# A change to a kernel

A Trainium2 kernel in raw Bass. Each change is traced through the code before it is run; then its result is given, and at the end why.

## The inputs

From the reference program:

~~~python
kernel_name = 'mk_prb_d1_jaxref_r8_880fde'
_drawn_inputs = setup_inputs
def setup_inputs(seed: int=0):
    np.random.seed(seed)
    _w = jnp.asarray
    def _L0_attn_setup():
        import jax, jax.numpy as jnp
        import numpy as np
        N_HEADS = 16
        D_HEAD = 128
        D_MODEL = 256
        MAXLEN = 256
        key = jax.random.key(seed)
        ks = jax.random.split(key, 9)
        b, t = (2, 256)
        hd = N_HEADS * D_HEAD
        init = 0.02
        return {'x': jax.random.normal(ks[0], (b, t, D_MODEL), dtype=jnp.float32), 'Wq': jax.random.normal(ks[1], (D_MODEL, hd), dtype=jnp.float32) * init, 'bq': jnp.zeros((hd,), dtype=jnp.float32), 'Wk': jax.random.normal(ks[2], (D_MODEL, hd), dtype=jnp.float32) * init, 'bk': jnp.zeros((hd,), dtype=jnp.float32), 'Wv': jax.random.normal(ks[3], (D_MODEL, hd), dtype=jnp.float32) * init, 'bv': jnp.zeros((hd,), dtype=jnp.float32), 'Wo': jax.random.normal(ks[4], (hd, D_MODEL), dtype=jnp.float32) * init, 'bo': jnp.zeros((D_MODEL,), dtype=jnp.float32)}
    _L0_attn_in = _L0_attn_setup()
    def _L0_ffn_setup():
        import jax, jax.numpy as jnp
        import numpy as np
        TOPK = 6
        CAP = 128
        ROUTE_SCALE = 1.0
        key = jax.random.key(seed)
        k = jax.random.split(key, 6)
        B, T, C = (2, 256, 256)
        E, H, HS = (64, 32, 64)
        std = 0.01
        return {'x': jax.random.normal(k[0], (B, T, C), jnp.float32), 'w_gate': jax.random.normal(k[1], (C, E), jnp.float32) * std, 'w_shared_up': jax.random.normal(k[2], (C, 2 * HS), jnp.float32) * std, 'w_shared_down': jax.random.normal(k[3], (HS, C), jnp.float32) * std, 'w_up': jax.random.normal(k[4], (E, C, 2 * H), jnp.float32) * std, 'w_down': jax.random.normal(k[5], (E, H, C), jnp.float32) * std}
    _L0_ffn_in = _L0_ffn_setup()
    _d = {'L0_attn_x': _L0_attn_in['x'], 'L0_attn_Wq': _L0_attn_in['Wq'], 'L0_attn_bq': _L0_attn_in['bq'], 'L0_attn_Wk': _L0_attn_in['Wk'], 'L0_attn_bk': _L0_attn_in['bk'], 'L0_attn_Wv': _L0_attn_in['Wv'], 'L0_attn_bv': _L0_attn_in['bv'], 'L0_attn_Wo': _L0_attn_in['Wo'], 'L0_attn_bo': _L0_attn_in['bo'], 'L0_ffn_w_gate': _L0_ffn_in['w_gate'], 'L0_ffn_w_shared_up': _L0_ffn_in['w_shared_up'], 'L0_ffn_w_shared_down': _L0_ffn_in['w_shared_down'], 'L0_ffn_w_up': _L0_ffn_in['w_up'], 'L0_ffn_w_down': _L0_ffn_in['w_down']}
    _x0 = _d['L0_attn_x']
    _d['L0_attn_x'] = jax.random.normal(jax.random.fold_in(jax.random.key(seed), 1), (4, 1024, 256), dtype=_x0.dtype)
    del _x0
    return _d
def setup_inputs(seed=0):
    import zlib
    import numpy as np
    out = dict(_drawn_inputs(seed))
    spreads = {'L0_attn_bq': (0.0, 0.8),
     'L0_attn_bk': (0.0, 0.8),
     'L0_attn_bv': (0.0, 0.1),
     'L0_attn_bo': (0.0, 0.1)}
    factors = {'L0_attn_Wq': 8.0,
     'L0_attn_Wk': 8.0,
     'L0_ffn_w_gate': 8.0,
     'L0_ffn_w_shared_up': 8.0,
     'L0_ffn_w_shared_down': 8.0,
     'L0_ffn_w_up': 8.0,
     'L0_ffn_w_down': 8.0}
    for name, (base, spread) in spreads.items():
        noise = np.random.default_rng([zlib.crc32(name.encode()), seed]).standard_normal(out[name].shape)
        drawn = base * np.exp(spread * noise) if base else spread * noise
        out[name] = jnp.asarray(drawn.astype(out[name].dtype))
    for name, factor in factors.items():
        out[name] = (out[name] * factor).astype(out[name].dtype)
    return out
~~~

## The kernel

This version passes the check below. Parts that the changes do not touch are left out, as marked.

~~~python
from contextlib import ExitStack
import concourse.bass as bass
from concourse import mybir
F32 = mybir.dt.float32
BF16 = mybir.dt.bfloat16
F16 = mybir.dt.float16
RMAX = bass.bass_isa.ReduceOp.max
U32 = mybir.dt.uint32
ALU = mybir.AluOpType
ACT = mybir.ActivationFunctionType
AX = mybir.AxisListType
P = 128
TOPK = 6
# ... lines 14 to 20 left out
def causal_attention_with_moe(nc, x, Wq, bq, Wk, bk, Wv, bv, Wo, bo, w_gate, w_sup, w_sdown, w_up, w_down, out):
    B, T, C = x.shape
    HD = Wq.shape[1]
    D = 128
    H = HD // D
    SCALE = float(D) ** -0.5
    KC = C // P
    NT = B * T // P
    TB = T // P
    TPH = T // H
    E = w_gate.shape[1]
    HE = w_down.shape[1]
    HS = w_sdown.shape[0]
    G4 = 4
# ... lines 35 to 44 stand in the diff
    with ExitStack() as ctx:
        def sb(name, shape, dt=F32):
            return ctx.enter_context(nc.sbuf_tensor(name, shape, dt))
        def sem(name):
            return ctx.enter_context(nc.semaphore(name))
        ctx.enter_context(nc.allow_non_contiguous_dma("small bias columns and weight slices"))
        resid = sb("resid", [P, NT, C])
        cvec = sb("cvec", [P, C])
# ... lines 53 to 58 left out
        wo = sb("wo", [P, 2, H, C], F16)
# ... lines 60 to 62 left out
        logit_scale = sb("logit_scale", [P, 1])
# ... lines 64 to 70 stand in the diff
        tmp_a = sb("tmp_a", [P, NT])
        tmp_b = sb("tmp_b", [P, NT])
        rstd = sb("rstd", [P, NT])
        neg_mean = sb("neg_mean", [P, NT])
        one_col = sb("one_col", [P, 1])
        w_gs = sb("w_gs", [P, KC, E + 2 * HS])
        w_sd = sb("w_sd", [2 * HS, C])
        iota_e = sb("iota_e", [P, E])
# ... lines 79 to 83 left out
        zeros = pro.enter_context(nc.sbuf_tensor("zeros", [P, 6 * C], F32))
        bvB = pro.enter_context(nc.sbuf_tensor("bvB", [P, H, P], F32))
        def psb(name, shape, dt=F32):
            return pro.enter_context(nc.sbuf_tensor(name, shape, dt))
# ... lines 88 to 96 left out
        pro.close()
# ... lines 98 to 105 stand in the diff
        gexp = bsb("gexp", [P, 2, HS])
        z = bsb("z", [P, 2, E])
# ... lines 108 to 113 stand in the diff
        slots_e = bsb("slots_e", [P, 2, E])
        over = bsb("over", [P, 2, E])
# ... lines 116 to 126 stand in the diff
        ps_y = ctx.enter_context(nc.psum_tensor("ps_y", [P, 512], F32))
# ... lines 128 to 148 left out
        zero_stored = sem("zero_stored")
        xn_in = [sem(f"xn_in{n}") for n in range(2)]
# ... lines 151 to 160 left out
        top_step = sem("top_step")
        index_ready = sem("index_ready")
# ... lines 163 to 172 left out
        base_step = sem("base_step")
# ... lines 174 to 182 stand in the diff
        q_full = sem("q_full")
# ... lines 184 to 211 left out
        ex_in = [sem(f"ex_in{u}") for u in range(2)]
# ... lines 213 to 219 left out
        eh_step = sem("eh_step")
# ... lines 221 to 223 left out
        ed_done = sem("ed_done")
# ... lines 225 to 231 stand in the diff
        nmax = sb("nmax", [P, TB])
# ... lines 233 to 238 left out
        xn0 = pro.enter_context(nc.sbuf_tensor("xn0", [P, TB, C], F32))
        pro.close()
        stg = [t[:] for t in stg] + [resid[:, 2 * TB:, :].rearrange("p t c -> p (t c)")]
# ... lines 242 to 247 left out
        qT = tmp.enter_context(nc.sbuf_tensor("qT", [P, 2, 2, T], F16))
# ... lines 249 to 260 stand in the diff
        S_BANK = (0, 1, 2, 3, 0, 2, 0, 2)
        S_FREED = (-2, -2, -1, -1, 1, 3, 4, 5)
        P_AT = (0, 128, 384, 1152, 2048, 384, 1152, 2048)
        P_REUSE = (8, 8, 5, 5, 5, 3, 3, 3)
# ... lines 265 to 271 stand in the diff
        GATES = E + 2 * HS
# ... lines 273 to 275 left out
        def odd_part(i):
# ... lines 277 to 282 stand in the diff
            return i if j < 2 else 2 * i + (j > 4)
# ... lines 284 to 296 left out
        def _(sp):
            sp.dma_start(resid[:, 0:TB, :], x_v[:, 0:TB, :]).then_inc(x_in[0], 16)
# ... lines 299 to 303 left out
            sp.dma_start(cvec[:], bo.partition_broadcast(P)).then_inc(w_in, 16)
# ... lines 305 to 308 left out
            sp.dma_start(resid[:, TB:2 * TB, :], x_v[:, TB:2 * TB, :]).then_inc(x_in[1], 16)
            sp.wait_ge(xn0_ready, TB)
            sp.dma_start(xn_d, xn0[:]).then_inc(xn0_stored, 16)
# ... lines 312 to 318 stand in the diff
                    sp.wait_ge(xn0_stored, 16)
                    sp.wait_ge(zero_stored, 16 * (SLOTS // (4 * P) + 1))
# ... lines 321 to 327 stand in the diff
                    sp.dma_start(xnT_d[:, n, :, 2 * p * P:2 * (p + 1) * P], xnth[:, n, :, :]).then_inc(xt_stored, 16)
            def load_xT(b):
                sp.wait_ge(xt_stored, 32 * NC * b)
# ... lines 331 to 335 left out
            def transpose_probs(i, j):
                m = NC * i + j // 2
# ... lines 338 to 340 left out
                if j % 2 == 0 and m >= NC:
                    sp.wait_ge(o_done, m - NC + 1)
# ... lines 343 to 345 left out
            def store_out(b, lo, hi):
                sp.dma_start(out_v[:, b * TB + lo:b * TB + hi, :], resid[:, b * TB + lo:b * TB + hi, :]).then_inc(out_stored, 16)
            def attention(i0, i1):
                for i in range(i0, i1):
                    p = even_part(i)
                    if 0 <= p < NC:
                        load_rows(p)
# ... lines 353 to 359 stand in the diff
                            load_xT(i // H + 1)
                        transpose_probs(i, j)
                        if j == 5 and p >= NC:
                            store_columns(p)
            attention(0, SPLIT)
            for n in range(6):
                sp.wait_ge(scattered[n], 16 * TOPK * len(range(n, NT, 6)))
            sp.wait_ge(y_added, NC * SPLIT)
            rows_v = disp_d.rearrange("(g e p) c -> p g e c", e=EG, p=P)
            up_v = w_up.rearrange("e (k p) n -> p e k n", p=P)
            down_v = w_down.rearrange("(g e) h c -> (e h) g c", e=EG)
            def load_experts(g, first):
# ... lines 372 to 377 stand in the diff
                        sp.wait_ge(eu_done, 2 * g + u - 1)
                    for e in range(EG):
                        sp.dma_start(eup[:, u, e, :, :], up_v[:, bass.ds((2 * g + u) * EG + e, 1), :, :].rearrange("p a k n -> p (a k) n")).then_inc(eup_in[u], 16)
                for u in range(2):
                    if not first:
# ... lines 383 to 394 stand in the diff
        def _(pool):
            pool.memset(bias_rows[:], 0.0).then_inc(bias_zero, 1)
            pool.memset(zeros[:], 0.0).then_inc(const_ready, 1)
# ... lines 398 to 402 left out
            pool.memset(one_col[:], 1.0).then_inc(fill_ready, 1)
            pool.iota(iota_e[:], pattern=[[1, E]], base=0, channel_multiplier=0, allow_small_or_imprecise_dtypes=True).then_inc(fill_ready, 1)
# ... lines 405 to 422 left out
            def normalise(p, t):
                if t == 0:
# ... lines 425 to 431 stand in the diff
                    pool.wait_ge(chosen_ready, p + 1)
                    pool.tensor_tensor(half_mask[:], chosen[:, :, 0:3, :], chosen[:, :, 3:6, :], ALU.add).then_inc(mask_step, 1)
                elif n == 1:
                    pool.wait_ge(mask_step, 3 * p + 1)
                    pool.tensor_tensor(mask[:], half_mask[:, :, 0, :], half_mask[:, :, 1, :], ALU.add).then_inc(mask_step, 1)
                else:
                    pool.wait_ge(mask_step, 3 * p + 2)
                    pool.tensor_tensor(mask[:], mask[:], half_mask[:, :, 2, :], ALU.add).then_inc(mask_step, 1)
            def pick(p):
                pool.wait_ge(slot_step, 3 * p + 3)
                pool.tensor_tensor(picked[:], chosen[:], slots_e[:].unsqueeze(2).to_broadcast([P, 2, TOPK, E]), ALU.mult).then_inc(picked_ready, 1)
# ... lines 443 to 448 stand in the diff
                        pool.wait_ge(xn_in[t // 2 % 2], 16 * (t // 4 + 1))
                pool.indirect_dma_start(
# ... lines 451 to 462 stand in the diff
                        low_probs(i, j)
                        if even_part(i) >= NC and j in (2, 3):
                            normalise(even_part(i), j - 2)
                        if odd_part(i) >= 0 and j == 2:
                            add_chosen(odd_part(i), 0)
                        if odd_part(i) >= 0 and j == 3:
                            add_chosen(odd_part(i), 1)
                            add_chosen(odd_part(i), 2)
                        if not gathering and i >= 2 and j >= TB - TOPK:
                            scatter(i - 2, j - (TB - TOPK))
# ... lines 473 to 481 stand in the diff
        @block.tensor
        def _(pe):
# ... lines 484 to 498 left out
            def project_q(i, half, fresh=False):
# ... lines 500 to 510 left out
                if half == 0 and odd_part(i - 2) >= 0:
                    pe.wait_ge(bd_added, odd_part(i - 2) + 1)
# ... lines 513 to 710 left out
            def experts(g, first):
                for u in range(2):
                    n = 2 * g + u
                    pe.wait_ge(ex_in[u], 16 * (g + 1))
# ... lines 715 to 722 left out
                for u in range(2):
                    n = 2 * g + u
                    pe.wait_ge(eup_in[u], 16 * EG * (g + 1))
# ... lines 726 to 732 left out
                for u in range(2):
                    n = 2 * g + u
                    pe.wait_ge(eh_ready, n + 1)
                    pe.transpose(h_ps[u][:, 0:P], eh[:, u, :, :].rearrange("p e h -> p (e h)"), ident[:]).then_inc(eht_done, 1)
                for u in range(2):
# ... lines 738 to 740 left out
                    for e in range(EG):
                        mm = pe.matmul(out_ps[u][e], ehT[e * HE:(e + 1) * HE, u, :],
# ... lines 743 to 749 stand in the diff
            attention(SPLIT, B * H)
        @block.scalar
        def _(act):
            act.wait_ge(var_ready, 1)
            nc.scalar.activation(rstd[:, 0:TB], var[:, 0:TB], ACT.Sqrt).then_inc(std_ready, 1)
            for n in range(4):
                k, part = n % 2, n // 2
                act.wait_ge(xt0_done, n + 1)
                nc.scalar.copy(xT[:, 0, k, part * 512:(part + 1) * 512], ps_s[:, n // 2, n % 2 * 512:(n % 2 + 1) * 512]).then_inc(xt0_high, 1)
            def high_weights(n):
                act.wait_ge(wscale_step, 8 if n < 2 else 21)
                nc.scalar.activation((wq, wk, wv, wo)[n][:, 0, :, :].rearrange("p a b -> p (a b)"), stg[n],
                                     ACT.Copy, scale=scales[:, n:n + 1]).then_inc(whigh, 1)
# ... lines 763 to 768 left out
            def high_probs(i, j):
# ... lines 770 to 772 left out
                nc.scalar.copy(high_cols(j), prob_cols(j).rearrange("p (r k) -> p r k", k=P)).then_inc(p_high, 1)
            def high_k(i, half):
                act.wait_ge(k_done, 2 * i + half + 1)
                nc.scalar.activation(kT[:, i % 2, 0, half * 512:(half + 1) * 512], ps_t[:, half, :], ACT.Identity,
                                     bias=bkT[:, i % H:i % H + 1]).then_inc(k_high, 1)
# ... lines 778 to 784 left out
            def high_o(i, c):
# ... lines 786 to 789 left out
                nc.scalar.activation(oT[:, c % 2, 0, :], ps_o[:, 0:2 * P], ACT.Copy, scale=O_SHIFT).then_inc(o_high, 1)
            def copy_columns(p):
                act.wait_ge(bt_done, p + 1)
                if p:
                    act.wait_ge(bg_done, p)
                    act.wait_ge(slot_sum, p)
                nc.scalar.copy(xnt[:].rearrange("p k t -> p (k t)"), ps_t[:, 1, :]).then_inc(bt_copy, 1)
                if p >= NC:
                    if p > NC:
                        act.wait_ge(xt_stored, 32 * (p - NC))
                    nc.scalar.copy(xnth[:, 0, :, :].rearrange("p k t -> p (k t)"), ps_t[:, 1, :]).then_inc(bt_high, 1)
            def copy_gates(p):
                act.wait_ge(bg_done, p + 1)
                if p:
                    act.wait_ge(slot_sum, p)
                src = ps_t[:, 0, 0:2 * GATES].rearrange("p (t n) -> p t n", t=2)
                nc.scalar.copy(gy[:], src[:, :, E:]).then_inc(bg_copy, 1)
            def exp_gates(p):
# ... lines 808 to 810 left out
                nc.scalar.activation(gexp[:], gy[:, :, HS:], ACT.Exp, scale=-1.0).then_inc(bg_exp, 1)
            def exp_plus_one(p):
                act.wait_ge(bg_exp, 2 * p + 1)
                nc.scalar.activation(gexp[:], gexp[:], ACT.Identity, bias=one_col[:]).then_inc(bg_exp, 1)
            def copy_shared(p):
                act.wait_ge(bh_done, p + 1)
# ... lines 817 to 822 stand in the diff
                high_k(i0, 0)
                for i in range(i0, i1):
                    old, more = i > i0, i < i1 - 1
                    swap = turn(i, more)
                    if odd_part(i) >= 0:
                        copy_gates(odd_part(i))
# ... lines 829 to 834 left out
                    if i == 1:
                        act.wait_ge(wsplit[3], 1)
                        act.wait_ge(cvec_done, 1)
                        for b in range(2, B):
                            act.dma_start(resid[:, b * TB:(b + 1) * TB, :], x_v[:, b * TB:(b + 1) * TB, :]).then_inc(x_in[2], 16)
# ... lines 840 to 863 left out
                    if not swap:
                        high_v(i, 0)
# ... lines 866 to 872 stand in the diff
# ... lines 873 to 882 left out
                    if odd_part(i) >= 0:
                        copy_shared(odd_part(i))
                    high_probs(i, 5)
# ... lines 886 to 899 stand in the diff
                    act.wait_ge(et_done, n + 1)
                    nc.scalar.copy(exT[:, u, 0:2, :, :].rearrange("p e k s -> p (e k s)"), ps_s[:, u, 0:512]).then_inc(eta_ready, 1)
                for u in range(2):
                    n = 2 * g + u
                    act.wait_ge(eu_done, n + 1)
                    src = ps_t[:, u, 0:EG * 2 * HE].rearrange("p (e n) -> p e n", e=EG)[:, :, 0:HE]
                    nc.scalar.activation(eg[:, u, :, :], src, ACT.Exp, scale=-1.0).then_inc(eg_exp, 1)
                for u in range(2):
                    n = 2 * g + u
                    act.wait_ge(eht_done, n + 1)
                    nc.scalar.copy(ehT[:, u, :], (ps_o, ps_y)[u][:, 0:P]).then_inc(eht_ready, 1)
                for u in range(2):
                    n = 2 * g + u
                    act.wait_ge(ed_done, n + 1)
                    if not first:
                        act.wait_ge(eo_stored, 32 * g)
                    src = ps_t[:, :, 0:C] if u else ps_s[:, 0, :].rearrange("p (e c) -> p e c", e=2)[:, :, 0:C]
                    nc.scalar.copy(eo[:, u, 0:2, :], src).then_inc(eo_a, 1)
                for u in range(2):
# ... lines 919 to 921 left out
# ... lines 922 to 929 stand in the diff
# ... lines 930 to 935 left out
            def moments(n, cols):
                if n:
                    dve.wait_ge(ln_step, steps[0])
                if n == 0:
                    ln(V.tensor_tensor(mean[:, cols], me[:, cols], mo[:, cols], ALU.add))
# ... lines 941 to 950 left out
                elif n == 6:
                    V.tensor_scalar(var[:, cols], tmp_b[:, cols], 1.0 / C, EPS, ALU.mult, ALU.add).then_inc(var_ready, 1)
# ... lines 953 to 1052 left out
            def later_stats(i):
# ... lines 1054 to 1058 left out
                if i < 6:
                    for t in range(TB + 4 * i, TB + 4 * i + 4):
                        V.bn_stats(stats[:, t, :], resid[:, t, :]).then_inc(stats_done, 1)
                elif i == 6:
                    dve.wait_ge(stats_done, NT)
                    for n in range(7):
                        moments(n, cols)
                else:
# ... lines 1067 to 1069 left out
                    ln(V.tensor_scalar(neg_mean[:], mean[:], -1.0, None, ALU.mult))
            def low_columns(p):
                dve.wait_ge(bt_high, p - NC + 1)
                V.tensor_tensor(xnth[:, 1, :, :].rearrange("p k t -> p (k t)"), ps_t[:, 1, :],
                                xnth[:, 0, :, :].rearrange("p k t -> p (k t)"), ALU.subtract).then_inc(bt_low, 1)
            def take_logits(p):
                dve.wait_ge(bg_copy, p + 1)
                if p:
                    dve.wait_ge(top_step, 4 * p)
                src = ps_t[:, 0, 0:2 * GATES].rearrange("p (t n) -> p t n", t=2)
# ... lines 1080 to 1091 stand in the diff
                    dve.wait_ge(slot_ready, p)
                V.tensor_copy(i8f[:], i8[:]).then_inc(index_ready, 1)
                if p:
                    dve.wait_ge(picked_ready, p)
# ... lines 1096 to 1101 stand in the diff
                    V.reciprocal(gexp[:], gexp[:]).then_inc(gate_step, 1)
                elif n == 1:
                    dve.wait_ge(gate_step, 2 * p + 1)
                    V.tensor_tensor(gy[:, :, HS:], gy[:, :, HS:], gexp[:], ALU.mult).then_inc(gate_step, 1)
                else:
# ... lines 1107 to 1109 left out
                    V.tensor_tensor(sh[:], gy[:, :, 0:HS], gy[:, :, HS:], ALU.mult).then_inc(sh_ready, 1)
            def expert_slots(p):
# ... lines 1112 to 1115 left out
                V.tensor_tensor(slots_e[:], ps_t[:, 1, P:P + 2 * E].rearrange("p (t e) -> p t e", t=2),
                                slot_base[:].unsqueeze(1).to_broadcast([P, 2, E]), ALU.add).then_inc(slot_step, 1)
                dve.wait_ge(slot_step, 3 * p + 1)
                V.tensor_tensor(slot_base[:], ps_t[:, 1, P + 2 * E:P + 3 * E], slot_base[:], ALU.add).then_inc(base_step, 2)
            def overflow(p):
                V.tensor_tensor(over[:], slots_e[:], slot_last[:].unsqueeze(1).to_broadcast([P, 2, E]), ALU.is_gt).then_inc(slot_step, 1)
                dve.wait_ge(slot_step, 3 * p + 2)
# ... lines 1123 to 1128 stand in the diff
                dve.wait_ge(slot_sum, p + 1)
                V.tensor_scalar(slot_idx[:, 2 * p:2 * p + 2, :], i8f[:, :, 0:TOPK], float(SLOTS), None, ALU.min).then_inc(slot_ready, 1)
            def add_shared(p, added):
                dve.wait_ge(bd_done, p + 1)
                if added:
                    dve.wait_ge(y_added, added)
                rows = resid[:, 2 * p:2 * p + 2, :].rearrange("p t c -> p (t c)")
                V.tensor_tensor(rows, ps_t[:, 0, :], rows, ALU.add).then_inc(bd_added, 1)
            def full_q(i, half):
# ... lines 1138 to 1142 left out
                V.tensor_tensor(qf[:].rearrange("p (t m) -> p m t", m=H)[:, slots, :],
                                ps_t[:, half, :].rearrange("p (m t) -> p m t", m=H // 2),
                                bqT[:, slots].unsqueeze(2).to_broadcast([P, H // 2, TPH]), ALU.add).then_inc(q_full, 1)
# ... lines 1146 to 1149 left out
            def low_k(i, half):
                dve.wait_ge(k_high, 2 * i + half + 1)
                cols = slice(half * 512, (half + 1) * 512)
                V.scalar_tensor_tensor(kT[:, i % 2, 1, cols], ps_t[:, half, :], bkT[:, i % H:i % H + 1], kT[:, i % 2, 0, cols],
                                       ALU.add, ALU.subtract).then_inc(k_low, 1)
# ... lines 1155 to 1165 left out
            def invert_sums(i):
                dve.wait_ge(p_exp, TB * (i + 1))
                if i:
                    dve.wait_ge(y_added, NC * i)
                V.reciprocal(rinv[:], rsum[:, i % 2, :]).then_inc(r_step, 1)
            def scale_of_y(i):
                dve.wait_ge(r_step, 2 * i + 1)
                V.tensor_scalar(yscale[:], rinv[:], out_scale[:], None, ALU.mult, ALU.min, accum_out=yleast[:]).then_inc(r_step, 1)
            def low_o(i, c):
                dve.wait_ge(o_high, NC * i + c + 1)
                V.scalar_tensor_tensor(oT[:, c % 2, 1, :], ps_o[:, 0:2 * P], O_SHIFT, oT[:, c % 2, 0, :],
                                       ALU.mult, ALU.subtract).then_inc(o_low, 1)
            def add_y(i, c, mixed=0):
                dve.wait_ge(y_done, NC * i + c + 1)
                if c == 0:
                    dve.wait_ge(r_step, 2 * i + 2)
                if mixed:
                    dve.wait_ge(mix_step, mixed)
                if 2 <= i <= ROWS:
                    dve.wait_ge(bd_added, (i - 2) // 2 + (c > 0 or i % 2))
                for e in range(2):
                    j = 2 * c + e
                    row = resid[:, i // H * TB + j, :]
# ... lines 1189 to 1205 stand in the diff
                low_q(i0, 0)
                low_k(i0, 0)
                if i0 == 0:
                    weight_scales(1)
                    bank_scales(1)
# ... lines 1211 to 1221 stand in the diff
                    if odd >= 0:
                        take_logits(odd)
                    if late >= 0:
                        add_shared(late, NC * (i - 1))
# ... lines 1226 to 1260 left out
                    if odd >= 0:
                        shared_hidden(odd, 1)
# ... lines 1263 to 1267 left out
                    else:
                        if more:
                            low_q(i + 1, 0)
                        low_v(i, 0)
# ... lines 1272 to 1277 stand in the diff
                    mix_at(5)
# ... lines 1279 to 1286 left out
                        low_k(i + 1, 0)
# ... lines 1288 to 1296 stand in the diff
                        add_y(i - 1, 3, mixed(7))
# ... lines 1298 to 1302 left out
                for c in range(NC):
                    add_y(i, c)
# ... lines 1305 to 1321 stand in the diff
                    V.tensor_copy(exT[:, u, 2:4, :, :].rearrange("p e k s -> p (e k s)"), ps_s[:, u, 512:1024]).then_inc(etd_ready, 1)
                for u in range(2):
                    n = 2 * g + u
# ... lines 1325 to 1335 stand in the diff
                    dve.wait_ge(ed_done, n + 1)
                    if not first:
                        dve.wait_ge(eo_stored, 32 * g)
                    if u:
                        V.tensor_copy(eo[:, u, 2, :], ps_o[:, 0:C])
                        V.tensor_copy(eo[:, u, 3, :], ps_y[:, 0:C]).then_inc(eo_d, 1)
# ... lines 1342 to 1351 stand in the diff
        "L0_attn_bo", "L0_ffn_w_gate", "L0_ffn_w_shared_up", "L0_ffn_w_shared_down", "L0_ffn_w_up", "L0_ffn_w_down"]
# ... lines 1353 to 1368 left out
~~~

## The check

Each version is built for the chip and then run in the instruction-level simulator with its race detector on. The run must end, and the outputs must be finite and agree with the reference within bounds. A version can fail by a data race, a semaphore race, a deadlock, NaN or inf, wrong values, a read of memory that it has not written, or a refusal by the build. The simulator fills memory that was never written with NaN and refuses most reads of bytes that still belong to an earlier tile.

## Change 1, to the kernel above

~~~diff
--- before.py
+++ after.py
@@ -35,10 +35,12 @@
     NG = NT // G4
     EG = 4
     SLOTS = E * CAP
+    CW = C + 2 * TOPK
+    ACCS = 8
     assert C == 256 and T == 1024 and H == 16 and E == 64 and EG * HE == P and H * D == HD
     xn_d = nc.dram_tensor("xn_rows", (P, TB, C), F32, kind="Internal").ap()
     xnT_d = nc.dram_tensor("xn_columns", (P, 2, KC, NT * P), F16, kind="Internal").ap()
-    disp_d = nc.dram_tensor("dispatched", (SLOTS, C), F32, kind="Internal").ap()
+    disp_d = nc.dram_tensor("dispatched", (SLOTS, CW), F32, kind="Internal").ap()
     eout_d = nc.dram_tensor("expert_out", (SLOTS + P, C), F32, kind="Internal").ap()
     x_v = x.rearrange("b (t p) c -> p (b t) c", p=P)
     out_v = out.rearrange("b (t p) c -> p (b t) c", p=P)
@@ -64,7 +66,6 @@
         neg_scale = sb("neg_scale", [P, 1])
         out_scale = sb("out_scale", [P, 1])
         slot_idx = sb("slot_idx", [P, NT, TOPK], U32)
-        gate_w = sb("gate_w", [P, NT, TOPK])
         stats = sb("stats", [P, NT, 6])
         mean = sb("mean", [P, NT])
         var = sb("var", [P, NT])
@@ -98,8 +99,7 @@
         back = ExitStack()
         def bsb(name, shape, dt=F32):
             return back.enter_context(nc.sbuf_tensor(name, shape, dt))
-        v8all = bsb("v8all", [P, NT, 8])
-        xn = bsb("xn", [P, 3, 2, C])
+        xn = bsb("xn", [P, 3, 2, CW])
         xnt = bsb("xnt", [P, KC, 2 * P])
         gy = bsb("gy", [P, 2, 2 * HS])
         xnth = bsb("xnth", [P, 2, KC, 2 * P], F16)
@@ -108,6 +108,9 @@
         sh = bsb("sh", [P, 2, HS])
         i8 = bsb("i8", [P, 2, 8], U32)
         i8f = bsb("i8f", [P, 2, 8])
+        v8 = bsb("v8", [P, 2, 8])
+        wexp = bsb("wexp", [P, 2, TOPK])
+        wsum = bsb("wsum", [P, 2])
         chosen = bsb("chosen", [P, 2, TOPK, E], BF16)
         half_mask = bsb("half_mask", [P, 2, 3, E], BF16)
         mask = bsb("mask", [P, 2, E], BF16)
@@ -116,11 +119,8 @@
         hsT = bsb("hsT", [2 * HS, P])
         picked = bsb("picked", [P, 2, TOPK, E])
         back.close()
-        got = sb("got", [P, 2, TOPK, C])
-        wexp = sb("wexp", [P, NT, TOPK])
-        wsig = sb("wsig", [P, NT, TOPK])
-        wsum = sb("wsum", [P, NT])
-        spare = sb("spare", [P, 1792])
+        acc = sb("acc", [P, ACCS, C])
+        spare = sb("spare", [P, 3072])
         ps_s = ctx.enter_context(nc.psum_tensor("ps_s", [P, 2, 2 * 512], F32))
         ps_t = ctx.enter_context(nc.psum_tensor("ps_t", [P, 2, 512], F32))
         ps_o = ctx.enter_context(nc.psum_tensor("ps_o", [P, 512], F32))
@@ -174,9 +174,9 @@
         picked_ready = sem("picked_ready")
         slot_sum = sem("slot_sum")
         slot_ready = sem("slot_ready")
-        wexp_ready = sem("wexp_ready")
-        weight_step = sem("weight_step")
-        weight_ready = sem("weight_ready")
+        w_exp = sem("w_exp")
+        w_step = sem("w_step")
+        w_set = sem("w_set")
         xT_head = sem("xT_head")
         xT_in = sem("xT_in")
         q_done = sem("q_done")
@@ -225,7 +225,9 @@
         eo_a = sem("eo_a")
         eo_d = sem("eo_d")
         eo_stored = sem("eo_stored")
-        gathered = [sem(f"gathered{u}") for u in range(2)]
+        ew_step = sem("ew_step")
+        acc_set = sem("acc_set")
+        gathered = [sem(f"gathered{u}") for u in range(ACCS)]
         mix_step = sem("mix_step")
         out_stored = sem("out_stored")
         xT = sb("xT", [P, 2, KC, T], F16)
@@ -249,12 +251,14 @@
         qf = tmp.enter_context(nc.sbuf_tensor("qf", [P, T], F32))
         oT = tmp.enter_context(nc.sbuf_tensor("oT", [P, 2, 2, 2 * P], F16))
         tmp.close()
-        ex = sb("ex", [P, 2, EG, C])
+        ex = sb("ex", [P, 2, EG, CW])
         exT = sb("exT", [P, 2, EG, KC, P])
         eup = sb("eup", [P, 2, EG, KC, 2 * HE])
         edn = sb("edn", [P, 2, C])
         eg = sb("eg", [P, 2, EG, HE])
         eh = sb("eh", [P, 2, EG, HE])
+        esel = sb("esel", [P, 2, EG, TOPK])
+        ew = sb("ew", [P, 2, EG])
         ehT = sb("ehT", [P, 2, P])
         eo = sb("eo", [P, 2, EG, C])
         W_IN = 16 * 5
@@ -265,7 +269,9 @@
         P_SLOT = (0, 1, 2, 3, 4, 2, 3, 4)
         PT_AT = (0, 4, 12, 24)
         NC = TB // 2
-        MIX_LAG = 12
+        MIX_LAG = 6
+        MIX_STEP = 4
+        GROUP = 4
         NP = NT // 2
         ROWS = 2 * NP
         SPLIT = ROWS + 2
@@ -277,6 +283,10 @@
             return i // 2 if i % 2 == 1 and i < ROWS else -1
         def late_part(i):
             return i // 2 - 1 if i % 2 == 0 and 2 <= i <= ROWS else -1
+        def mix_slot(t):
+            return (t // GROUP + 1) * GROUP * TOPK + MIX_LAG + MIX_STEP * (t % GROUP)
+        def mixed_by(n):
+            return sum(mix_slot(t) <= n for t in range(NT))
         def turn(i, more):
             return more and i % H == H - 1
         def p_uses(i, j):
@@ -312,7 +322,7 @@
             sp.wait_ge(const_ready, 1)
             zv = disp_d.rearrange("(n p r) c -> n p (r c)", p=P, r=4)
             for n in range(SLOTS // (4 * P)):
-                sp.dma_start(zv[n], zeros[:, 0:4 * C]).then_inc(zero_stored, 16)
+                sp.dma_start(zv[n], zeros[:, 0:4 * CW]).then_inc(zero_stored, 16)
             sp.dma_start(eout_d[SLOTS:SLOTS + P, :], zeros[:, 0:C]).then_inc(zero_stored, 16)
             def load_rows(p):
                 if p == 0:
@@ -321,7 +331,7 @@
                 if p == 3:
                     for n in range(2):
                         sp.wait_ge(scattered[n], 16 * TOPK)
-                sp.dma_start(xn[:, p % 3, :, :], xn_d[:, 2 * p:2 * p + 2, :]).then_inc(xn_in[p % 2], 16)
+                sp.dma_start(xn[:, p % 3, :, 0:C], xn_d[:, 2 * p:2 * p + 2, :]).then_inc(xn_in[p % 2], 16)
             def store_columns(p):
                 sp.wait_ge(bt_low, p - NC + 1)
                 for n in range(2):
@@ -353,7 +363,7 @@
                     for b in range(B - 1):
                         if i == SPLIT + (b + 1) * TB + 1:
                             sp.wait_ge(y_added, NC * H * (b + 1))
-                            sp.wait_ge(mix_step, (TOPK + 1) * TB * (b + 1))
+                            sp.wait_ge(mix_step, TB * (b + 1))
                             store_out(b, 0, TB)
                     for j in range(TB):
                         if j == 1 and turn(i, i < B * H - 1):
@@ -372,6 +382,7 @@
                 for u in range(2):
                     if not first:
                         sp.wait_ge(et_done, 2 * g + u - 1)
+                        sp.wait_ge(ew_step, 3 * (2 * g + u - 1))
                     sp.dma_start(ex[:, u, :, :], rows_v[:, bass.ds(2 * g + u, 1), :, :].rearrange("p a e c -> p (a e) c")).then_inc(ex_in[u], 16)
                 for u in range(2):
                     if not first:
@@ -383,12 +394,12 @@
                         sp.wait_ge(ed_done, 2 * g + u - 1)
                     sp.dma_start(edn[:, u, :], down_v[:, bass.ds(2 * g + u, 1), :].rearrange("p a c -> p (a c)")).then_inc(edn_in[u], 16)
             load_experts(0, True)
-            with sp.Fori(1, E // EG // 2) as g:
+            for g in range(1, E // EG // 2):
                 load_experts(g, False)
             attention(SPLIT, B * H)
             for c in range(NC):
                 sp.wait_ge(y_added, NC * (B * H - 1) + c + 1)
-                sp.wait_ge(mix_step, (TOPK + 1) * NT)
+                sp.wait_ge(mix_step, NT)
                 store_out(B - 1, 2 * c, 2 * c + 2)
             sp.wait_ge(out_stored, 16 * (B - 1 + NC))
         @block.gpsimd
@@ -425,7 +436,7 @@
                     pool.wait_ge(ln_ready, 2)
                     for n in range(2):
                         pool.wait_ge(scattered[2 * (p % 3) + n], 16 * TOPK * (p // 3))
-                pool.tensor_scalar(xn[:, p % 3, t, :], resid[:, 2 * p + t, :], neg_mean[:, 2 * p + t:2 * p + t + 1],
+                pool.tensor_scalar(xn[:, p % 3, t, 0:C], resid[:, 2 * p + t, :], neg_mean[:, 2 * p + t:2 * p + t + 1],
                                    rstd[:, 2 * p + t:2 * p + t + 1], ALU.add, ALU.mult).then_inc(xn_norm, 1)
             def add_chosen(p, n):
                 if n == 0:
@@ -443,6 +454,7 @@
             def scatter(t, k):
                 if t % 2 == 0 and k == 0:
                     pool.wait_ge(slot_ready, t // 2 + 1)
+                    pool.wait_ge(w_set, 3 * (t // 2 + 1))
                     if t == 0:
                         pool.wait_ge(zero_stored, 16 * (SLOTS // (4 * P) + 1))
                     if t < TB:
@@ -451,12 +463,14 @@
                     out=disp_d, out_offset=bass.IndirectOffsetOnAxis(ap=slot_idx[:, t, k:k + 1], axis=0),
                     in_=xn[:, t // 2 % 3, t % 2, :], in_offset=None, bounds_check=SLOTS - 1, oob_is_err=False).then_inc(scattered[t % 6], 16)
             def gather(t, k):
-                if t > 1:
-                    pool.wait_ge(mix_step, (TOPK + 1) * (t - 2) + k + 1)
+                if k:
+                    pool.wait_ge(gathered[t % ACCS], 16 * (TOPK * (t // ACCS) + k))
+                else:
+                    pool.wait_ge(acc_set, t + 1)
                 pool.indirect_dma_start(
-                    out=got[:, t % 2, k, :], out_offset=None, in_=eout_d,
+                    out=acc[:, t % ACCS, :], out_offset=None, in_=eout_d,
                     in_offset=bass.IndirectOffsetOnAxis(ap=slot_idx[:, t, k:k + 1], axis=0),
-                    bounds_check=SLOTS + P - 1, oob_is_err=False).then_inc(gathered[t % 2], 16)
+                    bounds_check=SLOTS + P - 1, oob_is_err=True, compute_op=ALU.add).then_inc(gathered[t % ACCS], 16)
             def attention(i0, i1, gathering):
                 for i in range(i0, i1):
                     for j in range(TB):
@@ -473,9 +487,9 @@
                         if odd_part(i) >= 0 and j == TB - 1:
                             pick(odd_part(i))
                         if gathering:
-                            t, k = divmod(TB * (i - SPLIT) + j, TOPK + 1)
-                            if t < NT and k < TOPK:
-                                gather(t, k)
+                            g, n = divmod(TB * (i - SPLIT) + j, GROUP * TOPK)
+                            if g < NT // GROUP:
+                                gather(GROUP * g + n % GROUP, n // GROUP)
             attention(0, SPLIT, False)
             pool.wait_ge(eo_stored, 16 * E // EG)
             attention(SPLIT, B * H, True)
@@ -743,7 +757,7 @@
                                        edn[e * HE:(e + 1) * HE, u, :], start=True, stop=True)
                     mm.then_inc(ed_done, 1)
             experts(0, True)
-            with pe.Fori(1, E // EG // 2) as g:
+            for g in range(1, E // EG // 2):
                 experts(g, False)
             pe.wait_ge(eo_a, E // EG)
             pe.wait_ge(eo_d, E // EG)
@@ -817,6 +831,27 @@
                 if p:
                     act.wait_ge(bd_done, p)
                 nc.scalar.copy(hsT[:], ps_t[:, 1, 0:P]).then_inc(bh_copy, 1)
+            def exp_weights(p):
+                act.wait_ge(top_step, 4 * p + 2)
+                if p:
+                    act.wait_ge(w_step, 3 * p)
+                    act.wait_ge(w_set, 3 * p)
+                nc.scalar.activation(wexp[:], v8[:, :, 0:TOPK], ACT.Exp, scale=-1.0).then_inc(w_exp, 1)
+            def weights_plus_one(p):
+                act.wait_ge(w_exp, 2 * p + 1)
+                nc.scalar.activation(wexp[:], wexp[:], ACT.Identity, bias=one_col[:]).then_inc(w_exp, 1)
+            def set_weights(p):
+                act.wait_ge(index_ready, p + 1)
+                nc.scalar.copy(xn[:, p % 3, :, C + TOPK:CW], i8f[:, :, 0:TOPK]).then_inc(w_set, 1)
+                act.wait_ge(w_step, 3 * p + 3)
+                for t in range(2):
+                    nc.scalar.activation(xn[:, p % 3, t, C:C + TOPK], wexp[:, t, :], ACT.Copy, scale=wsum[:, t:t + 1]).then_inc(w_set, 1)
+            def clear(t):
+                if t >= ACCS:
+                    act.wait_ge(mix_step, t - ACCS + 1)
+                else:
+                    act.wait_ge(eo_stored, 16 * E // EG)
+                nc.scalar.copy(acc[:, t % ACCS, :], cvec[:]).then_inc(acc_set, 1)
             def attention(i0, i1):
                 high_q(i0, 0)
                 high_q(i0, 1)
@@ -866,7 +901,11 @@
                         high_v(i, 1)
                         if more:
                             high_q(i + 1, 1)
+                    if odd_part(i) >= 0:
+                        exp_weights(odd_part(i))
                     high_probs(i, 3)
+                    if odd_part(i) >= 0:
+                        weights_plus_one(odd_part(i))
                     softmax_exp(i, 4)
                     if swap:
                         high_q(i + 1, 0)
@@ -886,14 +925,17 @@
                     softmax_exp(i, 6)
                     high_o(i, 0)
                     high_probs(i, 6)
+                    if odd_part(i) >= 0:
+                        set_weights(odd_part(i))
+                    if i0:
+                        for t in range(ACCS, NT):
+                            if TB * (i - i0) <= mix_slot(t - ACCS) + 2 < TB * (i - i0 + 1):
+                                clear(t)
                     softmax_exp(i, 7)
                 high_probs(i1 - 1, 7)
                 for c in range(1, NC):
                     high_o(i1 - 1, c)
             attention(0, SPLIT)
-            act.wait_ge(top_step, 4 * NP)
-            act.wait_ge(slot_sum, NP)
-            nc.scalar.activation(wexp[:], v8all[:, :, 0:TOPK], ACT.Exp, scale=-1.0).then_inc(wexp_ready, 1)
             def experts(g, first):
                 for u in range(2):
                     n = 2 * g + u
@@ -922,8 +964,10 @@
                     dst = eout_d[0:SLOTS, :].rearrange("(g e p) c -> p g e c", e=EG, p=P)
                     act.dma_start(dst[:, bass.ds(n, 1), :, :].rearrange("p a e c -> p (a e) c"), eo[:, u, :, :]).then_inc(eo_stored, 16)
             experts(0, True)
-            with act.Fori(1, E // EG // 2) as g:
+            for g in range(1, E // EG // 2):
                 experts(g, False)
+            for t in range(ACCS):
+                clear(t)
             attention(SPLIT, B * H)
         @block.vector
         def _(dve):
@@ -1080,12 +1124,14 @@
                 V.tensor_scalar(z[:], src[:, :, 0:E], LOGIT_LOW, LOGIT_HIGH, ALU.max, ALU.min).then_inc(z_taken, 1)
             def top_values(p):
                 dve.wait_ge(z_taken, p + 1)
+                if p:
+                    dve.wait_ge(w_exp, 2 * p)
                 for t in range(2):
-                    V.max(v8all[:, 2 * p + t, :], z[:, t, :]).then_inc(top_step, 1)
+                    V.max(v8[:, t, :], z[:, t, :]).then_inc(top_step, 1)
             def top_indices(p):
                 dve.wait_ge(top_step, 4 * p + 2)
                 for t in range(2):
-                    V.max_index(i8[:, t, :], v8all[:, 2 * p + t, :], z[:, t, :]).then_inc(top_step, 1)
+                    V.max_index(i8[:, t, :], v8[:, t, :], z[:, t, :]).then_inc(top_step, 1)
             def choose(p):
                 dve.wait_ge(top_step, 4 * p + 4)
                 if p:
@@ -1096,6 +1142,18 @@
                 dve.wait_ge(index_ready, p + 1)
                 V.tensor_tensor(chosen[:], iota_e[:].unsqueeze(1).unsqueeze(1).to_broadcast([P, 2, TOPK, E]),
                                 i8f[:, :, 0:TOPK].unsqueeze(3).to_broadcast([P, 2, TOPK, E]), ALU.is_equal).then_inc(chosen_ready, 1)
+            def weight_sums(p, n):
+                if n == 0:
+                    dve.wait_ge(w_exp, 2 * p + 2)
+                    V.reciprocal(wexp[:], wexp[:]).then_inc(w_step, 1)
+                elif n == 1:
+                    dve.wait_ge(w_step, 3 * p + 1)
+                    if p:
+                        dve.wait_ge(w_set, 3 * p)
+                    V.tensor_reduce(wsum[:], wexp[:], AX.X, ALU.add).then_inc(w_step, 1)
+                else:
+                    dve.wait_ge(w_step, 3 * p + 2)
+                    V.reciprocal(wsum[:], wsum[:]).then_inc(w_step, 1)
             def shared_hidden(p, n):
                 if n == 0:
                     dve.wait_ge(bg_exp, 2 * p + 2)
@@ -1123,6 +1181,7 @@
                 V.scalar_tensor_tensor(slots_e[:], over[:], 4.0 * SLOTS, slots_e[:], ALU.mult, ALU.add).then_inc(slot_step, 1)
             def slot_indices(p):
                 dve.wait_ge(picked_ready, p + 1)
+                dve.wait_ge(w_set, 3 * p + 3)
                 if p:
                     dve.wait_ge(slot_ready, p)
                 V.tensor_reduce(i8f[:, :, 0:TOPK], picked[:], AX.X, ALU.add).then_inc(slot_sum, 1)
@@ -1189,17 +1248,10 @@
                     ins = V.scalar_tensor_tensor(out=row, in0=ps_y[:, e * C:(e + 1) * C], scalar=yscale[:, j:j + 1], in1=row,
                                                  op0=ALU.mult, op1=ALU.add)
                 ins.then_inc(y_added, 1)
-            def mix(t, k, added):
-                if k == 0:
-                    dve.wait_ge(gathered[t % 2], 16 * TOPK * (t // 2 + 1))
-                if t + k:
-                    dve.wait_ge(mix_step, (TOPK + 1) * t + k)
+            def mix(t, added):
+                dve.wait_ge(gathered[t % ACCS], 16 * TOPK * (t // ACCS + 1))
                 dve.wait_ge(y_added, added)
-                if k < TOPK:
-                    V.scalar_tensor_tensor(out=resid[:, t, :], in0=got[:, t % 2, k, :], scalar=gate_w[:, t, k:k + 1], in1=resid[:, t, :],
-                                           op0=ALU.mult, op1=ALU.add).then_inc(mix_step, 1)
-                else:
-                    V.tensor_tensor(resid[:, t, :], resid[:, t, :], cvec[:], ALU.add).then_inc(mix_step, 1)
+                V.tensor_tensor(resid[:, t, :], acc[:, t % ACCS, :], resid[:, t, :], ALU.add).then_inc(mix_step, 1)
             def attention(i0, i1, mixing):
                 full_q(i0, 0)
                 full_q(i0, 1)
@@ -1211,11 +1263,11 @@
                 for i in range(i0, i1):
                     old, more = i > i0, i < i1 - 1
                     def mix_at(j):
-                        n = TB * (i - i0) + j - MIX_LAG
-                        if mixing and 0 <= n < NT * (TOPK + 1):
-                            mix(n // (TOPK + 1), n % (TOPK + 1), NC * (i - 1) + j // 2)
+                        for t in range(NT if mixing else 0):
+                            if mix_slot(t) == TB * (i - i0) + j:
+                                mix(t, NC * (i - 1) + j // 2)
                     def mixed(j):
-                        return max(0, min(NT * (TOPK + 1), TB * (i - i0) + j - MIX_LAG + 1)) if mixing else 0
+                        return mixed_by(TB * (i - i0) + j) if mixing else 0
                     swap, even, odd, late = turn(i, more), even_part(i), odd_part(i), late_part(i)
                     block_max(i, 0)
                     mix_at(0)
@@ -1272,6 +1324,7 @@
                         low_v(i, 1)
                     if odd >= 0:
                         shared_hidden(odd, 2)
+                        weight_sums(odd, 0)
                     if i == 0:
                         low_weights(3)
                     block_max(i, 4)
@@ -1288,9 +1341,11 @@
                     if even >= NC:
                         low_columns(even)
                     if odd >= 0:
+                        weight_sums(odd, 1)
                         expert_slots(odd)
                     block_max(i, 6)
                     if odd >= 0:
+                        weight_sums(odd, 2)
                         overflow(odd)
                     mix_at(7)
                     if old:
@@ -1305,17 +1360,16 @@
                     if c < NC - 1:
                         low_o(i, c + 1)
             attention(0, SPLIT, False)
-            dve.wait_ge(wexp_ready, 1)
-            V.tensor_scalar(wexp[:], wexp[:], 1.0, None, ALU.add).then_inc(weight_step, 1)
-            dve.wait_ge(weight_step, 1)
-            V.reciprocal(wsig[:], wexp[:]).then_inc(weight_step, 1)
-            dve.wait_ge(weight_step, 2)
-            V.tensor_reduce(wsum[:], wsig[:], AX.X, ALU.add).then_inc(weight_step, 1)
-            dve.wait_ge(weight_step, 3)
-            V.reciprocal(wsum[:], wsum[:]).then_inc(weight_step, 1)
-            dve.wait_ge(weight_step, 4)
-            V.tensor_tensor(gate_w[:], wsig[:], wsum[:].unsqueeze(2).to_broadcast([P, NT, TOPK]), ALU.mult).then_inc(weight_ready, 1)
             def experts(g, first):
+                for u in range(2):
+                    n = 2 * g + u
+                    dve.wait_ge(ex_in[u], 16 * (g + 1))
+                    V.tensor_tensor(esel[:, u], ex[:, u, :, C + TOPK:CW], iota_e[:, EG * n:EG * (n + 1)].unsqueeze(2).to_broadcast([P, EG, TOPK]),
+                                    ALU.is_equal).then_inc(ew_step, 1)
+                    dve.wait_ge(ew_step, 3 * n + 1)
+                    V.tensor_tensor(esel[:, u], esel[:, u], ex[:, u, :, C:C + TOPK], ALU.mult).then_inc(ew_step, 1)
+                    dve.wait_ge(ew_step, 3 * n + 2)
+                    V.tensor_reduce(ew[:, u], esel[:, u], AX.X, ALU.add).then_inc(ew_step, 1)
                 for u in range(2):
                     n = 2 * g + u
                     dve.wait_ge(et_done, n + 1)
@@ -1325,11 +1379,14 @@
                     up = ps_t[:, u, 0:EG * 2 * HE].rearrange("p (e n) -> p e n", e=EG)
                     dve.wait_ge(eg_exp, n + 1)
                     V.tensor_scalar(eg[:, u], eg[:, u], 1.0, None, ALU.add).then_inc(eh_step, 1)
-                    dve.wait_ge(eh_step, 3 * n + 1)
+                    dve.wait_ge(eh_step, 4 * n + 1)
                     V.reciprocal(eh[:, u], eg[:, u]).then_inc(eh_step, 1)
-                    dve.wait_ge(eh_step, 3 * n + 2)
+                    dve.wait_ge(eh_step, 4 * n + 2)
+                    dve.wait_ge(ew_step, 3 * n + 3)
+                    V.tensor_tensor(eh[:, u], eh[:, u], ew[:, u].unsqueeze(2).to_broadcast([P, EG, HE]), ALU.mult).then_inc(eh_step, 1)
+                    dve.wait_ge(eh_step, 4 * n + 3)
                     V.tensor_tensor(eg[:, u], up[:, :, 0:HE], eh[:, u], ALU.mult).then_inc(eh_step, 1)
-                    dve.wait_ge(eh_step, 3 * n + 3)
+                    dve.wait_ge(eh_step, 4 * n + 4)
                     V.tensor_tensor(eh[:, u], up[:, :, HE:], eg[:, u], ALU.mult).then_inc(eh_ready, 1)
                 for u in range(2):
                     n = 2 * g + u
@@ -1342,10 +1399,9 @@
                     else:
                         V.tensor_copy(eo[:, u, 2:4, :], ps_s[:, 1, :].rearrange("p (e c) -> p e c", e=2)[:, :, 0:C]).then_inc(eo_d, 1)
             experts(0, True)
-            with dve.Fori(1, E // EG // 2) as g:
+            for g in range(1, E // EG // 2):
                 experts(g, False)
             dve.wait_ge(eo_stored, 16 * E // EG)
-            dve.wait_ge(weight_ready, 1)
             dve.wait_ge(bd_added, NP)
             attention(SPLIT, B * H, True)
 _INS = ["L0_attn_x", "L0_attn_Wq", "L0_attn_bq", "L0_attn_Wk", "L0_attn_bk", "L0_attn_Wv", "L0_attn_bv", "L0_attn_Wo",
~~~

### Trace

1. Hunks in order.
- `CW = C + 2*TOPK` = 268, `ACCS = 8`; `disp_d` rows widen to 268.
- `gate_w`, `v8all`, `got`, `wsig` go; `xn` becomes [P,3,2,268]; `v8`, `wexp`, `wsum` join the `bsb` stack; `acc` [P,8,256]; `spare` 1792 to 3072.
- Semaphores `w_exp`, `w_step`, `w_set`, `ew_step`, `acc_set`, eight `gathered`.
- `ex` widens; `esel`, `ew` are new; `MIX_LAG` 6, `MIX_STEP` 4, `GROUP` 4, `mix_slot`, `mixed_by`.
- SP: zero fill by 4*CW, row load into `0:C`, `mix_step` counts, `ew_step` wait, Fori unrolled.
- Pool: `normalise` into `0:C`, `scatter` waits `w_set`, `gather` accumulates into `acc`.
- ACT: `exp_weights`, `weights_plus_one`, `set_weights`, `clear`.
- DVE: `top_values`, `weight_sums`, `slot_indices`, `mix`, the `experts` weights; the old weight block goes.

2. Zero fill. `zv` is `(n p r) c -> n p (r c)` with r=4, so each row is 4*268 = 1072 elements; `zeros[:, 0:1072]` fits 6*256 = 1536. SLOTS = 64*128 = 8192 and 8192/512 = 16 DMAs cover `disp_d`. Closed. `zeros` belongs to `pro`, and its lifetime is guarded by the unchanged `zero_stored` users.

3. Space. Persistent: `gate_w` frees 32*6*4 = 768 bytes, `got` 2*6*256*4 = 12288, `wexp` and `wsig` 1536 together, `wsum` 128, `spare` 7168: 21888 freed. Added: `acc` 8192, `spare` 12288: 20480; `ex`, `esel` and `ew` add 608 more. The persistent total falls by 800. The `bsb` stack: `v8all` frees 1024; `xn` adds 6*12*4 = 288, `v8` 64, `wexp` 48, `wsum` 8: smaller by 616. `back.close()` then lets `acc` and `spare` lie over that stack: 20480 against the former 12288+768+768+128+7168 = 21120. The `spare` padding evidently keeps later names such as `xT` clear of the back region; the shrink is 640 against 616 (before padding). Both shift by about the same amount, so the margin loses 24 bytes at most. Whether that margin exists depends on the stack total: xn 3*2*268*4 = 6432, xnt 2048, gy 1024, xnth 2048, gexp 512, z 512, sh 512, i8 and i8f 128, v8 64, wexp 48, wsum 8, chosen 1536, half_mask 768, mask 256, slots_e 512, over 512, hsT 512, picked 3072: 20504. One line after `over` may lie in an omitted line (116 starts the hunk context, so `hsT` is visible there). 20504 against 20480 is an overhang of 24 bytes, before padding.

4. Is that overhang harmful? The tail of the stack is the end of `picked`; the next persistent allocation after `spare` in SBUF is `xT` (`nmax` lies on the line after `xT`). Sizes in bytes are to be checked again: `hsT = [2*HS, P]` = 128*4 = 512; `gexp` 2*64*4 = 512; `z` 2*64*4 = 512; `sh` 512; `gy` 2*128*4 = 1024; `xnt` 2*256*4 = 2048; `xnth` 2*2*256*2 = 2048; `chosen` 2*6*64*2 = 1536; `half_mask` 2*3*64*2 = 768; `mask` 256; `picked` 2*6*64*4 = 3072. Running sum: 6432, 8480, 9504, 11552, 12064, 12576, 13088, 13152, 13216, 13280, 13328, 13336, 14872, 15640, 15896, 16408, 16920, 17432, 20504. In the old version: 1024 + 6144 + 2048 + 1024 + 2048 + 512*3 + 128 + 1536 + 768 + 256 + 512*3 + 3072 = 21120, exactly the old `got`..`spare` total of 12288+768+768+128+7168 = 21120. So the old padding was an exact fit.

5. Does rounding of allocations alter this? With 32-byte rounding, `wexp` 48 becomes 64 and `wsum` 8 becomes 32, so the stack is 20504+16+24 = 20544 and the overhang is 64. Without rounding it is 24. In both cases the last bytes of `picked[:, 1, 5, 48..63]` share addresses with the head of `xT[:, 0, 0, 0:..]`, given that `xT` is the next SBUF allocation after `spare` (the lines between are PSUM tensors and semaphores in what is printed; lines 128 to 148 are left out). The exact fit of the old code says that nothing else was meant to lie there.

6. Are both live together? `xT[:, 0, k, ...]` is written by ACT in the prologue copies and by `load_xT(b)` on SP at the end of each batch, and read by the projections of every i in a batch. `picked` is written by Pool in `pick(p)` at j == TB-1 of odd i, for p = 0..15, i = 1..31. So during the first 32 heads, `picked` is written in columns that hold `xT`. `load_xT(1)` occurs at i=15, and heads of batch 0 read `xT` at i = 2, 3, ... after `pick(0)` at i=1. The Pool write `pool.tensor_tensor(picked[:], ...)` itself waits only `slot_step`; PE reads `xT[:, 0, 0, 0:12]`. Engines run in parallel and meet only through semaphores, as the Trainium skill's architecture page states.

7. Would the race detector meet it first? `pick(0)` writes at the end of i=1; `project_q`/k of i=2 on PE read `xT` near the same time, with `pick` waiting for DVE's `overflow` of the same head. No printed wait ties them, as far as traced here. If a chain did tie them, the values in `xT` would be picked products in place of F16 normalised columns, which are wrong values or NaN bit patterns.

8. Other places. `gather`: k=0 waits `acc_set >= t+1`; clears are issued in t order. For t=8, `mix_slot(0)` = 24+6 = 30; the clear at `mix_slot+2` = 32 comes in i-i0 = 4, and gather of group 2 starts at 48. Later k waits 16*(6*(t//8)+k) on its own `gathered`, so accumulates are serial, as the Trainium skill's DMA page demands. `gather(t,k)` with t = 4g+n%4, k = n//4: group 0 ends at n=23, mix at 30. Closed.

9. Weights. `exp_weights` then plus one, `weight_sums` reciprocal, sum, reciprocal: w_step 3p+1..3. `set_weights` reads `i8f` before `slot_indices` overwrites it, which waits `w_set` 3p+3. `iota_e[:, EG*n:...]` is compared with float indices; the slot's row carries weights. Zero rows of unused slots hold index 0 and weight 0, so `ew` is 0. `w_set` increments come from ACT alone. `eh_step` has four per n and `ew_step` three. Closed. `slots_e` clipping sends overflow to SLOTS, whose rows are zero.

10. `ex` reuse. SP waits `et_done` and `ew_step >= 3*(2g+u-1)`; for g=1, u=0 that is 3, covering n=0. Closed. `mix` reads `acc` after 16*6*(t//8+1) and adds to `resid`, ordered by `y_added`.

11. Weighing. The protocols of gather, clear, weights and expert scaling close. The SBUF sums do not: the stack under `back` needs 20504 bytes and `acc` plus `spare` cover 20480, where the former version matched at 21120 to the byte. The end of `picked` then lies over the start of `xT`, written by Pool each odd head and read by PE in later heads. The forecast is a data race met first, in the first pick; wrong values would be behind it. The doubt is the allocator's order and the omitted lines.

Verdict before the run: it fails with a data race (chance of passing: 22 in 100).

### Result

The version read memory that it had not written, or went out of bounds.

~~~text
RuntimeError: Attempt to read data for sbuf tensor xT (id: 69) accessed memory that's potentially conflicting with
  - picked (line 101, 
~~~

## Trying a fix

Steps 3 to 5 of the trace found this fault: the message names `xT` and `picked`, and the stack closed by `back.close()` needs at least 20504 bytes against 20480 in `acc` and `spare`. The printed message is cut after `picked`, so further entries are unknown.

~~~diff
--- before.py
+++ after.py
@@ -121,5 +121,5 @@
         back.close()
         acc = sb("acc", [P, ACCS, C])
-        spare = sb("spare", [P, 3072])
+        spare = sb("spare", [P, 3232])
         ps_s = ctx.enter_context(nc.psum_tensor("ps_s", [P, 2, 2 * 512], F32))
         ps_t = ctx.enter_context(nc.psum_tensor("ps_t", [P, 2, 512], F32))
~~~

With 3232 columns, `acc` and `spare` take 8192 + 12928 = 21120 bytes, the length of the passing version, so 20504 bytes plus rounding fit and any left-out stack on the same base stays covered. The cost is 640 bytes. Removing `gate_w` frees 768 while `ex`, `esel` and `ew` add 608, so the expert phase stays 160 bytes under the old total. A second fault in the new accumulating gather or in left-out lines remains the risk. Chance of passing: 77 in 100.

The patched version passed the check.

The run confirms that a longer `spare` closes the overlap and that change 1 otherwise passes this check; the patched version was not run on a chip. The patch cures the fault, adds no order and gives up 640 bytes. How much padding the allocator adds stays unproven. The forecast's "any left-out stack on the same base stays covered" is a guess at left-out lines.

## Why change 1 failed

The rule that decides comes from the check's text: most reads of bytes that still belong to an earlier tile are refused. After `back.close()` the stack's bytes are free for later names, so `acc` and `spare` alone keep a later live tensor clear. Before the change, cover and stack were equal, which protected these lines. A chip would be harmed too (not run): by the code, Pool writes products over normalised columns that are read later.

The trace in hindsight. Steps 3 to 6 found the cause; steps 7 and 11 are wrong. Step 11 says "The forecast is a data race met first, in the first pick". That took Pool's pick and PE's reads of `xT` as unordered, but the waits of this kernel order them. Step 7 asked "Would the race detector meet it first?" and answered with "No printed wait ties them", although `k_high` and `slot_step` tie PE's earlier read to the first pick and `picked_ready` and `q_full` tie the pick to PE's next one, and, for the ordered case, wrong values or NaN; the refused read was left out. The check's own text fits two tensors on one address exactly, and needs no unordered pair. The result was a refused read, not a race report.

Step 6 also names `xT[:, 0, 0, 0:12]`, which is 24 bytes of F16 and fits the unpadded sum only; with the 32-byte padding of step 5 it would be 0:32. Neither the message nor the patched version settles which holds, since 21120 bytes cover both. Step 3's "24 bytes at most" does not hold if tensors are padded: the overhang is then the 64 bytes of step 5.

To carry over. When tensors on a closed `ExitStack` change size, add up the bytes against whatever later tensors cover that range, padding included. If live tensors then overlap and waits order the write after the earlier accesses of those bytes and before the next read, forecast the refused read of another tensor's bytes, not a race.
